# A change to a kernel

A Trainium2 kernel in Tile. Each change is traced through the code before it is run; then its result is given, and at the end why.

## The inputs

From the reference program:

~~~python
kernel_name = 'mk_gnn_resnorm_d2_gnn_r32_04fd47'
~~~

The reference program's inputs, by name, type and shape:

~~~text
x: float32 [3125, 128]
src: int32 [100000]
dst: int32 [100000]
edge_attr_16: float32 [100000, 16]
edge_type_4: int32 [100000]
L0_gnn_W: float32 [128, 128]
L0_gnn_b: float32 [128]
L1_gnn_rel_emb: float32 [4, 8]
L1_gnn_W_l: float32 [4, 128, 512]
L1_gnn_b_l: float32 [4, 512]
L1_gnn_W_r: float32 [4, 128, 512]
L1_gnn_b_r: float32 [4, 512]
L1_gnn_W_e: float32 [4, 24, 512]
L1_gnn_att: float32 [4, 4, 128]
L1_gnn_bias: float32 [4, 128]
L1_gnn_gate: float32 [4]
L1_gnn_g1: float32 [128]
L1_gnn_bt1: float32 [128]
L1_gnn_g2: float32 [128]
L1_gnn_bt2: float32 [128]
L1_gnn_Wf1: float32 [128, 256]
L1_gnn_bf1: float32 [256]
L1_gnn_Wf2: float32 [256, 128]
L1_gnn_bf2: float32 [128]
~~~

## The kernel

This version passes the check below. Parts that the changes do not touch are left out, as marked.

~~~python
from contextlib import ExitStack
import concourse.bass as bass
import concourse.tile as tile
from concourse import mybir
from concourse.bass import ds
from concourse.masks import make_identity
from concourse._compat import with_exitstack
F32 = mybir.dt.float32
I32 = mybir.dt.int32
U16 = mybir.dt.uint16
BF16 = mybir.dt.bfloat16
AF = mybir.ActivationFunctionType
OP = mybir.AluOpType
AX = mybir.AxisListType
ENG = mybir.EngineType
PSUM = bass.MemoryType.PSUM
DRAM = bass.MemoryType.DRAM
P = 128
N = 3125
E = 100000
F = 128
R = 4
H = 4
HC = H * F
DE = 16
DR = 8
NB = P - DE
NBLK = -(-N // NB)
NK = NBLK * R
EP = 125
EJ = E // EP
NCH = 4
CJ = EJ // NCH
NT = (E + NK * (P - 1)) // P
NTC = -(-NT // P)
PW = 2 + DE
TW = HC + H
BIG = 1.0e30
EPS = 1.0e-5
SLOPE = 0.2
# ... lines 41 to 43 left out
def general(ctx: ExitStack, tc: tile.TileContext, a, out):
    nc = tc.nc
    NLAST = N - (NBLK - 1) * NB
    consts = ctx.enter_context(tc.tile_pool(name="consts", bufs=1))
    dram = ctx.enter_context(tc.tile_pool(name="dram", bufs=1, space=DRAM))
# ... lines 49 to 53 left out
    def bcast(src, n, parts):
        return bass.AP(tensor=src.tensor, offset=src.offset, ap=[[0, parts], [1, n]])
    ident = consts.tile([P, P], F32, name="ident")
    make_identity(nc, ident)
    iota_nb = consts.tile([P, NB], F32, name="iota_nb")
    nc.gpsimd.iota(iota_nb, pattern=[[1, NB]], base=0, channel_multiplier=0,
                   allow_small_or_imprecise_dtypes=True)
    ones = consts.tile([P, P], F32, name="ones")
# ... lines 62 to 69 left out
    with tc.tile_pool(name="srt", bufs=1) as srt, tc.tile_pool(name="srt2", bufs=3) as srt2, \
            tc.tile_pool(name="srtp", bufs=1, space=PSUM) as srtp:
# ... lines 72 to 86 left out
        nc.gpsimd.iota(lt_i, pattern=[[1, EP]], base=0, channel_multiplier=-1)
        nc.vector.tensor_scalar(lt, lt_i, 0.0, None, op0=OP.is_gt)
        tcol = srt.tile([P, NTC], F32, name="tcol")
        nc.gpsimd.iota(tcol, pattern=[[P, NTC]], base=0, channel_multiplier=1,
                       allow_small_or_imprecise_dtypes=True)
# ... lines 92 to 100 left out
        nc.vector.scalar_tensor_tensor(key_b, blk, float(R), typ_i, op0=OP.mult, op1=OP.add)
# ... lines 102 to 137 left out
        base = srt.tile([EP, NCH, NK], F32, name="base")
# ... lines 139 to 168 left out
        for keep, of in ((keep0, blk_i), (keep1, key_f)):
# ... lines 170 to 196 left out
    edges = ctx.enter_context(tc.tile_pool(name="edges", bufs=1))
    sp = edges.tile([P, NT, PW], F32, name="sp")
    nc.sync.dma_start(sp, sorted_d.rearrange("(p t) w -> p t w", p=P))
    def src_of(t):
        return bass.IndirectOffsetOnAxis(ap=sp[:, t, 0:1].bitcast(I32), axis=0)
    h_all = edges.tile([NB, NBLK, F], F32, name="h_all")
    with tc.tile_pool(name="l0c", bufs=1) as l0c, tc.tile_pool(name="l0", bufs=4) as l0, \
            tc.tile_pool(name="l0p", bufs=4, space=PSUM) as l0p:
# ... lines 205 to 214 left out
        accp = l0.tile([NB, F + 1], F32, name="acc0")
# ... lines 216 to 225 left out
            acc = l0.tile([NB, F + 1], F32, name="acc0")
# ... lines 227 to 240 left out
    with tc.tile_pool(name="m0c", bufs=1) as m0c, tc.tile_pool(name="m0", bufs=3) as m0, \
            tc.tile_pool(name="m0p", bufs=2, space=PSUM) as m0p:
# ... lines 243 to 250 left out
            xb = m0.tile([NB, F], F32, name="xb")
# ... lines 252 to 282 left out
    l1c = ctx.enter_context(tc.tile_pool(name="l1c", bufs=1))
    wl = l1c.tile([F, R, TW], F32, name="wl")
# ... lines 285 to 289 left out
    with tc.tile_pool(name="tbc", bufs=1) as tbc, tc.tile_pool(name="tb", bufs=2) as tb, \
            tc.tile_pool(name="tbp", bufs=2, space=PSUM) as tbp:
        wr = tbc.tile([F, R, TW], F32, name="wr")
# ... lines 293 to 295 left out
        cw = tbc.tile([DR + 2, R, HC], F32, name="cw")
# ... lines 297 to 299 left out
        cr = tbc.tile([DR + 2, R], F32, name="cr")
# ... lines 301 to 303 left out
        cb = tbc.tile([NB, R, TW], F32, name="cb")
        for r in range(R):
            cp = tbp.tile([NB, HC], F32, name="xp")
# ... lines 307 to 309 left out
        def with_att(w, n):
            for r in range(R):
                tmp = tb.tile([P, HC], F32, name="tmp")
# ... lines 313 to 322 left out
        for b in range(NBLK):
            htp = tbp.tile([F, NB], F32, name="htp")
            nc.tensor.transpose(htp, h_all[:, b], ident[:NB, :NB])
            ht = tb.tile([F, NB], F32, name="ht")
            nc.scalar.activation(ht, htp, AF.Copy)
            row = tb.tile([NB, R, TW], F32, name="row")
            xa = tbp.tile([NB, R, H], F32, name="xa")
            for r in range(R):
                xp = tbp.tile([NB, HC], F32, name="xp")
# ... lines 332 to 336 left out
    with tc.tile_pool(name="at", bufs=3) as at, tc.tile_pool(name="atp", bufs=1, space=PSUM) as atp:
# ... lines 338 to 343 left out
        def stage_a(t):
# ... lines 345 to 349 left out
            k = nc.values_load(key_i[0:1, t:t + 1], engines=[ENG.SP], min_val=0, max_val=NK - 1,
                               skip_runtime_bounds_check_because="clamped when computed")
# ... lines 352 to 365 left out
        def stage_c(t):
            d = T[t]
            r = nc.values_load(rel_i[0:1, t:t + 1], engines=[ENG.PE, ENG.DVE], min_val=0, max_val=R - 1,
                               skip_runtime_bounds_check_because="masked when computed")
# ... lines 370 to 384 left out
        def stage_d(t):
# ... lines 386 to 389 left out
            tm = at.tile([NB, H], F32, name="tm")
# ... lines 391 to 394 left out
            me = at.tile([NB, H], F32, name="meff")
# ... lines 396 to 415 left out
        def stage_f(t):
# ... lines 417 to 420 left out
            dn = atp.tile([NB, H], F32, name="sm", bufs=2)
# ... lines 422 to 438 left out
    with tc.tile_pool(name="fc", bufs=1) as fc, tc.tile_pool(name="fw", bufs=1) as fw, \
            tc.tile_pool(name="fp", bufs=2, space=PSUM) as fp:
        def row(name, n, parts=NB):
# ... lines 442 to 472 left out
        for b in range(NBLK):
            ag = fw.tile([NB, R, TW], F32, name="ag")
            for r in range(R):
                k = b * R + r
                lk = nc.values_load(last1_i[0:1, k:k + 1], engines=[ENG.SP], min_val=0, max_val=NT,
                                    skip_runtime_bounds_check_because="a tile's index or NT by construction")
# ... lines 479 to 507 left out
            tmp = fw.tile([NB, F], F32, name="tmp")
# ... lines 509 to 513 left out
        for b in range(NBLK):
# ... lines 515 to 518 left out
            tp = fp.tile([F, NB], F32, name="hm")
# ... lines 520 to 555 left out
W = 12
WW = 16
UQ, UP = 80, 152
WA = 32
WQ = 64
# ... lines 561 to 566 stand in the diff
NP = 3200
NB2 = NP // P
NPW = NP + WQ
XW = HC + H
RW = 4 * P + 2
LO = -1.0e28
class Ordered:
    def __init__(self, tc, engine):
        self.tc, self.engine, self.last = tc, engine, None
    def __getattr__(self, name):
# ... lines 577 to 580 left out
                self.tc.add_manual_dep(ins.ins, self.last,
                                       mybir.DependencyInfo(mybir.DependencyClass.NoSync, mybir.DependencyReason.DATA),
                                       reason="order of issue")
            self.last = ins.ins.name
            return ins
# ... lines 586 to 591 stand in the diff
@with_exitstack
def gnn_kernel(ctx: ExitStack, tc: tile.TileContext, a, out):
    nc = tc.nc
    fp_ = ctx.enter_context(tc.tile_pool(name="flag", bufs=1))
    flag = fp_.tile([1, 1], I32, name="flag")
    windows(tc, a, out, flag)
    v = nc.values_load(flag[0:1, 0:1], min_val=0, max_val=1,
                       skip_runtime_bounds_check_because="a comparison's result")
# ... lines 600 to 602 left out
def windows(ctx: ExitStack, tc: tile.TileContext, a, out, flag):
    nc = tc.nc
    cst = ctx.enter_context(tc.tile_pool(name="cst", bufs=1))
    dram = ctx.enter_context(tc.tile_pool(name="fdram", bufs=1, space=DRAM))
    S = {}
    seg_d = S["seg_d"] = dram.tile([TT, P], BF16, name="seg_d")
    rm_d = S["rm_d"] = dram.tile([TT, RW], BF16, name="rm_d")
    fl_d = dram.tile([3, TT], F32, name="fl_d")
    eam_d = dram.tile([NQ, P, 512], F32, name="eam_d")
    xl_d = dram.tile([NP * R, XW], F32, name="xl_d")
    xr_d = dram.tile([NP * R * 2, HC], F32, name="xr_d")
# ... lines 614 to 620 stand in the diff
    tk = S["tk"] = cst.tile([16, 2 * TT], BF16, name="tk")
    ns2 = S["ns2"] = cst.tile([16, 2 * TT], BF16, name="ns2")
    iw = cst.tile([P, P], F32, name="iw")
    pid = cst.tile([P, 1], I32, name="pid")
# ... lines 625 to 631 stand in the diff
    make_identity(nc, ident)
    nc.gpsimd.iota(iw, pattern=[[1, P]], base=0, channel_multiplier=0, allow_small_or_imprecise_dtypes=True)
    nc.gpsimd.iota(pid, pattern=[[0, 1]], base=0, channel_multiplier=1)
    nc.gpsimd.iota(ir, pattern=[[1, R]], base=0, channel_multiplier=0, allow_small_or_imprecise_dtypes=True)
    def bcast(src, n, parts):
        return bass.AP(tensor=src.tensor, offset=src.offset, ap=[[0, parts], [1, n]])
    def of_tile(t, col):
        return bass.IndirectOffsetOnAxis(ap=col[:, t:t + 1], axis=0)
    xr_n = xr_d.rearrange("(n k) c -> n k c", k=2 * R)
    def node(t, eng):
        return nc.values_load(d0_i[0:1, t:t + 1], engines=[eng], min_val=0, max_val=N - 1,
                              skip_runtime_bounds_check_because="a node's number")
    def onehot8(pool, g, w, ve=nc.vector):
# ... lines 645 to 648 left out
    def ints(pool, name, op, v, op2=None, v2=None):
        t = pool.tile([P, 1], I32, name=name)
        nc.vector.tensor_scalar(t, pid, v, v2, op0=op, op1=op2) if op2 else \
            nc.vector.tensor_scalar(t, pid, v, None, op0=op)
        f = pool.tile([P, 1], F32, name=name + "f")
        nc.vector.tensor_copy(f, t)
# ... lines 655 to 664 stand in the diff
        with tc.tile_pool(name="pr", bufs=1) as pr, tc.tile_pool(name="prp", bufs=2, space=PSUM) as prp:
            n0 = (TC - 1) * TR * P
            full = (E - n0) // P
            def rows(name, key, pad, eng):
                t = pr.tile([TR, TC, P], I32, name=name)
                nc.vector.memset(t[:, TC - 1], pad)
# ... lines 671 to 676 left out
            def floats(name, t):
                f = pr.tile([TR, TC, P], F32, name=name)
                nc.vector.tensor_copy(f, t)
                return f
            def to_e(dst_t, f):
                for c0, c1 in ((0, 4), (4, TC)):
                    tp = prp.tile([P, 4, TR], F32, name="tp")
                    for c in range(c0, c1):
# ... lines 685 to 690 stand in the diff
            thr = pr.tile([1, NQ], F32, name="thr")
            nc.vector.memset(thr, 0.0)
# ... lines 693 to 706 stand in the diff
            for i, e in enumerate((0, P - 1)):
                fp_ = prp.tile([TC, TR], F32, name="fp_")
                nc.tensor.transpose(fp_, dst[:, :, e], ident[:TR, :TR])
                nc.vector.tensor_copy(fl[:, i], fp_)
            ti = pr.tile([TC, TR], F32, name="ti")
            nc.gpsimd.iota(ti, pattern=[[1, TR]], base=0, channel_multiplier=TR,
                           allow_small_or_imprecise_dtypes=True)
# ... lines 714 to 716 left out
            for k, t1 in ((2, 4 * UP), (4, 4 * UQ)):
                v0 = w0.rearrange("c (a k) -> c a k", k=k)
                df, mk = (kd[:, i].rearrange("c (a k) -> c a k", k=k) for i in range(2))
                nc.vector.tensor_scalar(kd[:, 1], ti, float(t1), None, op0=OP.is_lt)
                nc.vector.tensor_tensor(df, v0[:, :, 0:1].to_broadcast([TC, TR // k, k]), v0, op=OP.subtract)
                nc.vector.tensor_mul(df, df, mk)
                nc.vector.tensor_add(w0, w0, kd[:, 0])
            nc.sync.dma_start(fl_d.rearrange("i (c p) -> c i p", p=TR), fl)
            rfl = pr.tile([16, 3, TT], F32, name="rfl")
# ... lines 726 to 731 stand in the diff
            nc.vector.tensor_tensor(loc, dst, wt.unsqueeze(2).to_broadcast([TR, TC, P]), op=OP.subtract)
            to_e(loc_e, loc)
            lastt = E // P
            assert E - lastt * P == 32
            nc.vector.memset(loc_e[32:64, lastt:], -1.0)
# ... lines 737 to 745 stand in the diff
            nc.vector.scalar_tensor_tensor(seg, loc, float(R), typ, op0=OP.mult, op1=OP.add)
            nc.sync.dma_start(seg_d.rearrange("(c p) e -> p c e", p=TR), seg)
            rm = pr.tile([TR, TC, RW], BF16, name="rm")
            b, k, f, l = (rm[:, :, o:o + P] for o in (0, P + 2, 2 * P + 2, 3 * P + 2))
            nc.vector.memset(k[:, :, 0:1], 0.0)
            nc.vector.tensor_tensor(k[:, :, 1:], dst[:, :, 1:], dst[:, :, :P - 1], op=OP.is_equal)
# ... lines 752 to 755 left out
            nc.vector.tensor_tensor(src, dst, dst[:, :, 0:1].to_broadcast([TR, TC, P]), op=OP.is_equal)
            nc.vector.tensor_tensor(f, src, nsr.unsqueeze(2).to_broadcast([TR, TC, P]), op=OP.mult)
            nc.vector.tensor_tensor(l, dst, dst[:, :, P - 1:].to_broadcast([TR, TC, P]), op=OP.is_equal)
            nc.sync.dma_start(rm_d.rearrange("(c p) x -> p c x", p=TR), rm)
            nc.vector.tensor_tensor(src[:, :, 1:], dst[:, :, 1:], dst[:, :, :P - 1], op=OP.is_lt)
            nc.vector.tensor_reduce(bad[:TR, 0:1], src[:, :, 1:], AX.XY, OP.add)
# ... lines 762 to 781 stand in the diff
            nc.vector.tensor_scalar(flag, bs, 0.0, None, op0=OP.is_gt)
            lk = pr.tile([16, TT, 2], F32, name="lk")
            nc.vector.memset(lk[:, 0, 0:1], 0.0)
            nc.vector.tensor_tensor(lk[:, 1:, 0], rF[:, 1:], rL[:, :TT - 1], op=OP.is_equal)
            nc.vector.tensor_tensor(lk[:, :, 1], rF, rL, op=OP.is_equal)
            lkf = lk.rearrange("p t i -> p (t i)")
            nc.vector.tensor_scalar(tb[:, :2 * TT], lkf, 1.0, BIG, op0=OP.subtract, op1=OP.mult)
            nc.vector.memset(tb[:, 2 * TT:], -BIG)
            nc.vector.tensor_copy(tk, lkf)
            nsv = ns2.rearrange("p (t i) -> p t i", i=2)
            nc.vector.memset(nsv[:, :, 1], 1.0)
            nc.vector.tensor_scalar(nsv[:, :, 0], lk[:, :, 1], -1.0, 1.0, op0=OP.mult, op1=OP.add)
        with tc.tile_pool(name="m0c", bufs=1) as m0c, tc.tile_pool(name="l0", bufs=2) as l0, \
                tc.tile_pool(name="l0e", bufs=1) as l0e, tc.tile_pool(name="m0", bufs=2) as m0, \
# ... lines 796 to 803 stand in the diff
            def bank():
# ... lines 805 to 817 stand in the diff
                for i in range(2):
                    for r in range(R):
                        p0 = r * 2 * DE + i * DE
                        sp.dma_start(we[p0:p0 + DE], a["L1_gnn_W_e"][r, 0:DE, :])
                        sp.dma_start(attr[p0:p0 + DE], bcast(a["L1_gnn_att"][r], HC, DE))
                sp.dma_start(arow, a["L1_gnn_att"].rearrange("r h c -> (r h) c"))
            def load_table_weights():
                sp.dma_start(w0, a["L0_gnn_W"])
# ... lines 826 to 833 stand in the diff
                act.activation(weh, we, AF.Copy)
                ve.tensor_sub(wel, we, weh.bitcast(F32))
                ve.tensor_mul(attr, attr, we)
                v2 = l0e.tile([P, H], F32, name="v2")
                ve.tensor_reduce(v2, attr.rearrange("p (h c) -> p h c", h=H), AX.X, OP.add)
                ve.tensor_scalar(v2, v2, SLOPE, None, op0=OP.mult)
# ... lines 840 to 843 left out
                for i in range(2):
                    ve.tensor_copy(vw[:, i, 16 * i:16 * i + 16].rearrange("p (h r) -> p h r", r=R),
                                   v2.unsqueeze(2).to_broadcast([P, H, R]))
                    for h in range(H):
                        ve.tensor_scalar(attw[:, h, i, 16 * i + 4 * h:16 * i + 4 * h + 4],
                                         atp_.rearrange("p (r h) -> p h r", r=R)[:, h], 1.0 - SLOPE, None, op0=OP.mult)
            def places():
                fbv = fb.rearrange("p (u i) -> p u i", i=4)
                i4 = l0e.tile([P, 4], F32, name="i4")
                ve.tensor_scalar(i4, iw[:, :4], p5, None, op0=OP.is_equal)
                ve.tensor_scalar(rv, fbv[:, :, 0], -1.0, p31, op0=OP.mult, op1=OP.add)
# ... lines 855 to 930 stand in the diff
            def turned(u):
                mp, m = bank(), X.pop(("em", u))
                for q in range(4):
                    pe.transpose(mp[:, q], m[:, q].rearrange("p r x -> p (r x)"), ident)
                em = X["emt", u] = l0.tile([P, 4, P], F32R, name="emt", bufs=4)
                act.activation(em, mp, AF.Copy)
            def keep(u):
                sp.dma_start(eam_d[u], X.pop(("emt", u)).bitcast(F32).rearrange("p q e -> p (q e)"))
            def sums0(u):
                o = X.pop(("oh", u))
                sg = l0p.tile([P, F + 1], F32, name="sg")
                for i in range(4):
                    t = 4 * u + i
# ... lines 944 to 951 stand in the diff
            def out0(u):
                g, q = X.pop(("sgs", u)), X.pop(("ohq", u))
                fo = X["fo", u] = l0p.tile([P, 2, WQ], F32, name="fo")
                pe.matmul(fo[:, 0], g[:, :F], q, start=True, stop=True)
                pe.matmul(fo[:, 1], g[:, F:].to_broadcast([P, P]), q, start=True, stop=True)
# ... lines 957 to 963 stand in the diff
                d = {}
                def new(name, shape, bufs=3, dt=F32):
# ... lines 966 to 980 stand in the diff
                    z = new("z0", [P, F])
                    ve.scalar_tensor_tensor(z, mw[:, :F], dg, b0, op0=OP.mult, op1=OP.add)
                    ve.tensor_scalar_min(new("ng", [P, F]), z, 0.0)
                    ve.tensor_scalar(z, z, 0.0, -1.0, op0=OP.max, op1=OP.add)
                    ve.tensor_add(z, z, d["xb"])
# ... lines 986 to 993 left out
                def scaled():
                    mv = d["mv"]
                    ve.reciprocal(mv[:, 1:2], mv[:, 1:2])
                    ve.tensor_scalar(new("y0", [P, F]), d["z0"], mv[:, 0:1], mv[:, 1:2],
                                     op0=OP.subtract, op1=OP.mult)
                def turn():
                    sp.dma_start(h_d[b], d["y0"])
# ... lines 1001 to 1025 stand in the diff
                at_step(s + 3, "ve", stats)
# ... lines 1027 to 1064 stand in the diff
            tc.tile_pool(name="atp", bufs=1, space=PSUM) as atp:
        p64, p16 = ints(ac, "p64", OP.logical_shift_right, 1), ints(ac, "p16", OP.bitwise_and, 15)
        p4, pi = ints(ac, "p4", OP.bitwise_and, 3), ints(ac, "pi", OP.logical_shift_right, 5)
        pu = ints(ac, "pu", OP.logical_shift_right, 2, OP.bitwise_and, 4)
        ph = ints(ac, "ph", OP.logical_shift_right, 2, OP.bitwise_and, 3)
# ... lines 1070 to 1072 left out
        nc.vector.scalar_tensor_tensor(pqh, pq, float(H), ph, op0=OP.mult, op1=OP.add)
# ... lines 1074 to 1078 left out
        tps = atp.tile([16, P], F32, name="row", bufs=2)
# ... lines 1080 to 1096 left out
        RG, EG = 3, 2 * GT
# ... lines 1098 to 1105 left out
        Q, G = {}, {}
        pe, ve, act, pool, sp = (Ordered(tc, e) for e in (nc.tensor, nc.vector, nc.scalar, nc.gpsimd, nc.sync))
# ... lines 1108 to 1110 left out
        def load_rows(u):
# ... lines 1112 to 1114 left out
            d["sg"] = at.tile([P, 512], BF16, name="sg", bufs=3)
            sv = S["seg_d"][u * 4:u * 4 + 4, :]
            sp.dma_start(d["sg"], bass.AP(tensor=sv.tensor, offset=sv.offset, ap=[[0, P], [1, 512]]))
            if u % 2 == 0:
                g = G[u // 2] = {}
                g["rm"] = at.tile([P, RW], BF16, name="rm", bufs=5)
                rv_ = S["rm_d"][u * 4:u * 4 + 8, :]
# ... lines 1122 to 1132 left out
        def load(u):
            d = Q[u]
            d["xl"] = at.tile([P, 4, XW], F32, name="xl", bufs=10)
            for i in range(4):
                pool.indirect_dma_start(out=d["xl"][:, i], out_offset=None, in_=xl_d,
                                        in_offset=of_tile(u * 4 + i, S["xli_e"]))
# ... lines 1139 to 1169 left out
        def score_edges(u):
            d, g = Q[u], G[u // 2]
            if u % 2 == 0:
                g["row"] = atp.tile([P, P], F32, name="row", bufs=2)
# ... lines 1174 to 1186 left out
            ve.tensor_tensor_scan(m, b, d["row"], -BIG, op0=OP.add, op1=OP.max)
# ... lines 1188 to 1216 left out
        def ends_p(g):
            d = G[g]
            d["xp"] = atp.tile([16, GT, 4], F32, name="sm_p")
            pe.matmul(d["xp"], hrsel, d["x"], start=True, stop=True)
        def ends(g):
            xp = G[g]["xp"]
# ... lines 1223 to 1228 left out
        def joint(g):
            c0, n = g * 2 * GT, min(WJ, 2 * TT - g * 2 * GT)
            k0 = g % RG * EG
# ... lines 1232 to 1362 left out
    with tc.tile_pool(name="fc", bufs=1) as fc, tc.tile_pool(name="fw", bufs=3) as fw, \
            tc.tile_pool(name="fp", bufs=2, space=PSUM) as fp:
# ... lines 1365 to 1407 left out
            tmp = fw.tile([P, F], F32, name="tmp")
# ... lines 1409 to 1473 left out
~~~

## The check

Each version is built for the chip and then run in the instruction-level simulator with its race detector on. The run must end, and the outputs must be finite and agree with the reference within bounds. A version can fail by a data race, a semaphore race, a deadlock, NaN or inf, wrong values, a read of memory that it has not written, or a refusal by the build. The simulator fills memory that was never written with NaN and refuses most reads of bytes that still belong to an earlier tile. Tile gives a tile its slot at its first write; tiles of one tag take their slots in the order in which the code first writes them, while other ready work may be reordered; a deadlock over slots is found when the kernel is built.

## Change 1, to the kernel above

~~~diff
--- before.py
+++ after.py
@@ -561,6 +561,7 @@
 TT = 784
 TR = 112
 TC = TT // TR
+ER = 56
 GT = 8
 NGR = TT // GT
 NQ = TT // 4
@@ -586,6 +587,9 @@
         return issue
 def behind(b):
     return min(NQ, -(-int(TT * (P * (b + 1) / N) ** 0.5 + 6) // 4))
+UD, ND, SHI = 52, 240, NB2
+def counted(u):
+    return 8 if u < 24 else 12
 def windows_of(u):
     k = 4 if u < UQ else 2 if u < UP else 1
     return [(i, k) for i in range(0, 4, k)]
@@ -614,7 +618,7 @@
     h_d = dram.tile([NB2, P, F], F32, name="fh_d")
     ident = cst.tile([P, P], F32, name="f_ident")
     loc_e = cst.tile([P, TT], BF16, name="loc_e")
-    xli_e = S["xli_e"] = cst.tile([P, TT], I32, name="xli_e")
+    src_e = S["xli_e"] = cst.tile([P, TT], I32, name="src_e")
     typ_e = cst.tile([P, TT], BF16, name="typ_e")
     d0_i = S["d0_i"] = cst.tile([1, TT], I32, name="d0_i")
     tb = S["tb"] = cst.tile([16, 2 * TT + 1], BF16, name="tb")
@@ -625,7 +629,7 @@
     ir = cst.tile([P, R], F32, name="ir")
     attw = cst.tile([P, H, 2, WA], F32, name="attw")
     vw = cst.tile([P, 2, WA], F32, name="vw")
-    tng = cst.tile([P, TT, R], BF16, name="tng")
+    tm = tng = cst.tile([P, TT, R], BF16, name="tmr")
     rv = cst.tile([P, NQ], F32, name="rv")
     weh = cst.tile([P, HC], F32R, name="weh")
     wel = cst.tile([P, HC], F32R, name="wel")
@@ -655,10 +659,12 @@
         return f
     with tc.tile_pool(name="l0c", bufs=1) as l0c:
         acc0 = l0c.tile([P, 2, NPW], F32, name="acc0")
-        src_e = l0c.tile([P, TT], I32, name="src_e")
-        XG = 24
+        XG, TD = 24, 4 * UD
         xg = l0c.tile([P, XG, F + 1], F32, name="xg")
         nc.vector.memset(xg[:, :, F:], 1.0)
+        dc_i = l0c.tile([1, UD], I32, name="dc_i")
+        ic = l0c.tile([P, 12 * SHI], BF16, name="ic")
+        il = l0c.tile([P, P], BF16, name="il")
         pool = Ordered(tc, nc.gpsimd)
         def gather(t):
             pool.indirect_dma_start(out=xg[:, t % XG, :F], out_offset=None, in_=a["x"], in_offset=of_tile(t, src_e))
@@ -685,6 +691,9 @@
                         nc.tensor.transpose(tp[:, c - c0], f[:, c], ident[:TR, :TR])
                     nc.vector.tensor_copy(dst_t[:, c0 * TR:c1 * TR].rearrange("p (c t) -> p c t", t=TR),
                                           tp[:, :c1 - c0])
+            icf = pr.tile([P, 12 * SHI], F32, name="icf")
+            nc.gpsimd.iota(icf, pattern=[[1, 12 * SHI]], base=-200, channel_multiplier=0,
+                           allow_small_or_imprecise_dtypes=True)
             srci = rows("srci", "src", 0, nc.scalar)
             dsti = rows("dsti", "dst", N - 1, nc.sync)
             typi = rows("typi", "edge_type_4", R, nc.scalar)
@@ -693,14 +702,16 @@
             for b in range(NB2):
                 if behind(b) < NQ:
                     nc.vector.memset(thr[:, behind(b):behind(b) + 1], float(P * (b + 1)))
-            bad = pr.tile([P, 8], F32, name="bad")
+            bad = pr.tile([P, 11], F32, name="bad")
             nc.vector.memset(bad, 0.0)
             ones = pr.tile([P, 1], F32, name="ones")
             nc.vector.memset(ones, 1.0)
             nc.vector.memset(acc0, 0.0)
+            nc.vector.tensor_copy(ic, icf)
+            nc.vector.tensor_copy(il, iw)
             src = floats("src", srci)
             to_e(src_e, src)
-            for t in range(XG):
+            for t in range(TD, TD + XG):
                 gather(t)
             dst = floats("dst", dsti)
             fl = pr.tile([TC, 3, TR], F32, name="fl")
@@ -726,6 +737,7 @@
             nc.sync.dma_start(rfl.rearrange("p i t -> p (i t)"),
                               bass.AP(tensor=fl_d.tensor, offset=fl_d.offset, ap=[[0, 16], [1, 3 * TT]]))
             rF, rL, rB = (rfl[:, i] for i in range(3))
+            rF4, rL4 = (x[0:1].rearrange("p (u i) -> p u i", i=4) for x in (rF, rL))
             wt = prp.tile([TR, TC], F32, name="fp_")
             nc.tensor.transpose(wt, w0, ident[:TC, :TC])
             loc = pr.tile([TR, TC, P], F32, name="loc")
@@ -737,9 +749,9 @@
             nc.vector.memset(loc_e[64:, lastt:], -1.0)
             nc.vector.memset(loc_e[:, lastt + 1:], -1.0)
             nc.vector.tensor_copy(d0_i, rB[0:1])
+            nc.vector.tensor_scalar_min(dc_i, rF4[:, :UD, 0], float(ND - 1))
             typ = floats("typ", typi)
             to_e(typ_e, typ)
-            tm = l0c.tile([P, TT, R], BF16, name="tmr")
             nc.vector.tensor_tensor(tm, typ_e.unsqueeze(2).to_broadcast([P, TT, R]),
                                     ir.unsqueeze(1).to_broadcast([P, TT, R]), op=OP.is_equal)
             seg = pr.tile([TR, TC, P], BF16, name="seg")
@@ -762,20 +774,24 @@
             sj = pr.tile([1, TT], F32, name="sj")
             def count(j, n):
                 nc.vector.tensor_reduce(bad[0:1, j:j + 1], sj[:, :n], AX.X, OP.add)
-            rF4, rL4 = (x[0:1].rearrange("p (u i) -> p u i", i=4) for x in (rF, rL))
             for j, (w, x, y) in enumerate((
                     (W, rF[0:1], rL[0:1]), (WQ - WW + 1, rF4[:, :, 0], rF4[:, :, 3]),
                     (WW, rF4[:, :UQ, 0], rL4[:, :UQ, 3]), (WW, rF[0:1, 4 * UQ:4 * UP:2], rL[0:1, 4 * UQ + 1:4 * UP:2]))):
                 n = x.shape[1]
                 nc.vector.scalar_tensor_tensor(sj[:, :n], x, float(w - 1), y, op0=OP.add, op1=OP.is_lt)
                 count(1 + j, n)
+            for u0, u1, j in ((0, 24, 8), (24, UD, 9)):
+                nc.vector.scalar_tensor_tensor(sj[:, :u1 - u0], rF4[:, u0:u1, 0], float(counted(u0) - 1),
+                                               rL4[:, u0:u1, 3], op0=OP.add, op1=OP.is_lt)
+                count(j, u1 - u0)
+            nc.vector.tensor_scalar(bad[0:1, 10:11], rL[0:1, TD - 1:TD], float(ND - 1), None, op0=OP.is_gt)
             nc.vector.tensor_tensor(sj[:, :TT - 1], rF[0:1, 1:], rL[0:1, :TT - 1], op=OP.is_lt)
             count(5, TT - 1)
             nc.vector.tensor_tensor(sj[:, :NGR - 2], rF[0:1, 2 * GT::GT], rL[0:1, GT - 1:TT - 2 * GT:GT], op=OP.is_le)
             count(6, NGR - 2)
             nc.vector.tensor_tensor(sj[:, :NQ], rF4[:, :, 0], thr, op=OP.is_lt)
             count(7, NQ)
-            bp = prp.tile([1, 8], F32, name="bp", bufs=1)
+            bp = prp.tile([1, 11], F32, name="bp", bufs=1)
             nc.tensor.matmul(bp, ones, bad, start=True, stop=True)
             bs = pr.tile([1, 1], F32, name="bs")
             nc.vector.tensor_reduce(bs, bp, AX.X, OP.add)
@@ -796,8 +812,6 @@
                 tc.tile_pool(name="l0p", bufs=1, space=PSUM) as l0p, \
                 tc.tile_pool(name="m0p", bufs=1, space=PSUM) as m0p:
             pe, ve, act, sp = (Ordered(tc, e) for e in (nc.tensor, nc.vector, nc.scalar, nc.sync))
-            one = l0e.tile([1, 1], F32, name="one")
-            nc.vector.memset(one, 1.0)
             jobs = {}
             def at_step(s, eng, f):
                 jobs.setdefault((s, eng), []).append(f)
@@ -805,13 +819,20 @@
                 return l0p.tile([P, 4, P], F32, name="mp")
             we, attr = (m0.tile([P, HC], F32, name="xf") for _ in range(2))
             arow = l0e.tile([R * H, F], F32, name="arow")
-            fb = l0e.tile([P, TT], F32, name="fb")
             w0 = m0c.tile([F, F], F32, name="w0")
             b0 = m0c.tile([P, F], F32, name="b0")
             wl = m0c.tile([F, R, XW], F32, name="wl")
             wr = m0c.tile([F, R, HC], F32, name="wr")
-            cl = m0c.tile([P, R, XW], F32, name="cl")
-            cb = m0c.tile([P, R, HC], F32, name="cb")
+            fb = wl.rearrange("p r w -> p (r w)")[:, :TT]
+            cbl = m0c.tile([4, R, XW], F32R, name="cbl")
+            two = m0c.tile([4, 2, P], F32R, name="two")
+            ones = l0e.tile([P, P], F32, name="fones")
+            nc.vector.memset(ones, 1.0)
+            p2 = l0e.tile([4, 2], F32, name="p2")
+            nc.vector.tensor_scalar(p2[:, 0:1], pid[0:4], 2, None, op0=OP.is_lt)
+            nc.vector.tensor_scalar(p2[:, 1:2], pid[0:4], 2, None, op0=OP.is_ge)
+            for i in range(2):
+                nc.vector.tensor_scalar(two[:, i], ones[0:4], p2[:, i:i + 1], None, op0=OP.mult)
             cr = l0e.tile([DR + 1, R], F32, name="cr")
             nc.vector.memset(cr, 1.0)
             def load_edge_weights():
@@ -826,8 +847,6 @@
                 sp.dma_start(b0, bcast(a["L0_gnn_b"], F, P))
                 sp.dma_start(wl[:, :, :HC], a["L1_gnn_W_l"].rearrange("r f h -> f r h"))
                 sp.dma_start(wr, a["L1_gnn_W_r"].rearrange("r f h -> f r h"))
-                sp.dma_start(cl[:, :, :HC], bass.AP(tensor=a["L1_gnn_b_l"].tensor, offset=a["L1_gnn_b_l"].offset,
-                                                    ap=[[0, P], [HC, R], [1, HC]]))
                 with nc.allow_non_contiguous_dma(reason="32 values"):
                     sp.dma_start(cr[0:DR, :], a["L1_gnn_rel_emb"].rearrange("r d -> d r"))
             def edge_weights():
@@ -855,76 +874,94 @@
                 for i in range(4):
                     ve.scalar_tensor_tensor(rv, fbv[:, :, i], i4[:, i:i + 1], rv, op0=OP.mult, op1=OP.add)
             def rows_of_sources():
-                ve.tensor_scalar_min(xli_e, typ_e, float(R - 1))
-                ve.scalar_tensor_tensor(xli_e, src_e, R, xli_e, op0=OP.mult, op1=OP.add)
                 ve.tensor_scalar(tng, tm, 1.0, BIG, op0=OP.subtract, op1=OP.mult)
-            def linear_weights(r, w):
+                ve.tensor_scalar_min(typ_e, typ_e, float(R - 1))
+                ve.scalar_tensor_tensor(src_e, src_e, R, typ_e, op0=OP.mult, op1=OP.add)
+            def halves(r, p0, row):
+                n = row.shape[-1]
+                hi = m0.tile([1, 2, XW], F32R, name="xh")
+                act.activation(hi[:, 0, :n], row, AF.Copy)
+                ve.tensor_sub(hi[:, 1, :n], row, hi[:, 0, :n].bitcast(F32))
+                for i in range(2):
+                    sp.dma_start(cbl[p0 + i:p0 + i + 1, r, :n].bitcast(F32), hi[:, i, :n].bitcast(F32))
+            def linear_weights(r):
                 def f():
                     at_ = m0.tile([P, HC], F32, name="xf")
                     sp.dma_start(at_, bcast(a["L1_gnn_att"][r], HC, P))
-                    tmp = m0.tile([P, HC], F32, name="tmp", bufs=1)
-                    ve.tensor_mul(tmp, w[:, r, :HC], at_)
-                    ve.tensor_reduce(w[:, r, HC:XW], tmp.rearrange("p (h c) -> p h c", h=H), AX.X, OP.add)
-                    ve.tensor_scalar(w[:, r, HC:XW], w[:, r, HC:XW], SLOPE, None, op0=OP.mult)
+                    row = m0.tile([1, XW], F32, name="xlr", bufs=3)
+                    sp.dma_start(row[:, :HC], bcast(a["L1_gnn_b_l"][r], HC, 1))
+                    for w in (wl[:, r], row):
+                        n = w.shape[0]
+                        tmp = m0.tile([P, HC], F32, name="tmp", bufs=1)
+                        ve.tensor_mul(tmp[:n], w[:, :HC], at_[:n])
+                        ve.tensor_reduce(w[:, HC:XW], tmp[:n].rearrange("p (h c) -> p h c", h=H), AX.X, OP.add)
+                        ve.tensor_scalar(w[:, HC:XW], w[:, HC:XW], SLOPE, None, op0=OP.mult)
+                    halves(r, 0, row)
                 return f
             def constant(r):
                 def f():
                     cw = m0.tile([P, HC], F32, name="xf")[:DR + 1]
                     sp.dma_start(cw[0:DR], a["L1_gnn_W_e"][r, DE:DE + DR, :])
                     sp.dma_start(cw[DR:DR + 1], bcast(a["L1_gnn_b_r"][r], HC, 1))
-                    cp = bank().rearrange("p a b -> p (a b)")
-                    pe.matmul(cp, cr[:, r:r + 1].to_broadcast([DR + 1, P]), cw, start=True, stop=True)
-                    act.activation(cb[:, r], cp, AF.Copy)
+                    cp = bank().rearrange("p a b -> p (a b)")[0:1]
+                    pe.matmul(cp, cr[:, r:r + 1], cw, start=True, stop=True)
+                    halves(r, 2, cp)
                 return f
             p5, p31 = ints(l0e, "p5", OP.logical_shift_right, 5), ints(l0e, "p31", OP.bitwise_and, 31)
-            for i, f in enumerate([edge_weights, rows_of_sources] +
-                                  [linear_weights(r, w) for r in range(R) for w in (wl, cl)] +
+            for i, f in enumerate([edge_weights] +
+                                  [linear_weights(r) for r in range(R)] +
                                   [constant(r) for r in range(R)]):
-                at_step(4 + i, "ve", f)
+                at_step(3 + i, "ve", f)
             ees, erows = {}, {}
             def load_chunk(c):
-                rows = erows[c] = l0e.tile([TR, P * DE], F32, name="earow")
+                rows = erows[c] = l0e.tile([ER, P * DE], F32, name="earow")
                 v = a["edge_attr_16"].rearrange("e d -> (e d)")
                 w = P * DE
-                o = c * TR * w
-                full = min(TR, (E * DE - o) // w)
-                if full < TR:
+                o = c * ER * w
+                full = min(ER, (E * DE - o) // w)
+                if full < ER:
                     ve.memset(rows, 0.0)
                 sp.dma_start(rows[:full], v[o:o + full * w].rearrange("(p x) -> p x", x=w))
-                if full < TR:
+                if full < ER:
                     rest = E * DE - o - full * w
                     sp.dma_start(rows[full:full + 1, :rest],
                                  v[o + full * w:E * DE].rearrange("(q x) -> q x", q=1))
             def turn_chunk(c, k0):
                 if k0 == 0:
-                    ees[c] = l0.tile([P, TR, 2, DE], F32, name="ee")
+                    ees[c] = l0.tile([P, ER, 2, DE], F32, name="ee")
                 rv_, ee = erows[c].rearrange("p (e d) -> p d e", d=DE), ees[c]
-                tp = bank()[:, :, :TR]
+                tp = bank()[:, :, :ER]
                 for k in range(4):
-                    pe.transpose(tp[:, k], rv_[:, k0 + k], ident[:TR, :TR])
+                    pe.transpose(tp[:, k], rv_[:, k0 + k], ident[:ER, :ER])
                 hi = ee[:, :, 0, k0:k0 + 4]
                 tv = tp.rearrange("p k t -> p t k")
                 act.activation(hi.bitcast(F32R), tv, AF.Copy)
                 ve.tensor_sub(ee[:, :, 1, k0:k0 + 4], tv, hi)
-            QC = TR // 4
+            QC = ER // 4
+            NS = NQ - UD
+            def turned_by(s):
+                return min(NQ, (s + 1) * NQ // (NS - 4) + 1)
+            def step_of(u):
+                return next(s for s in range(NS) if turned_by(s) > u)
             load_chunk(0)
             sp.dma_start(fb, bcast(fl_d[2:3, :], TT, P))
+            places()
             load_edge_weights()
             load_table_weights()
             for k0 in range(0, DE, 4):
                 turn_chunk(0, k0)
-            for c in range(1, TC):
-                at_step(QC * (c - 1) + 3, "sp", lambda c=c: load_chunk(c))
+            for c in range(1, (TT // ER)):
+                at_step(step_of(QC * (c - 1) + 3), "sp", lambda c=c: load_chunk(c))
                 for k0 in range(0, DE, 4):
-                    at_step(QC * c - 9 + k0 // 2, "ve", lambda c=c, k0=k0: turn_chunk(c, k0))
+                    at_step(step_of(QC * c) - 7 + k0 // 4, "ve", lambda c=c, k0=k0: turn_chunk(c, k0))
             X = {}
             def onehot4(u):
                 o = X["oh", u] = l0.tile([P, 4, WA], F32, name="oh")
                 ve.tensor_tensor(o, loc_e[:, 4 * u:4 * u + 4].unsqueeze(2).to_broadcast([P, 4, WA]),
                                  iw[:, :WA].unsqueeze(1).to_broadcast([P, 4, WA]), op=OP.is_equal)
             def masked(u):
-                c, i0 = u // QC, u * 4 % TR
-                m = X["em", u] = l0.tile([P, 4, R, 2 * DE], F32, name="em", bufs=3)
+                c, i0 = u // QC, u * 4 % ER
+                m = X["em", u] = l0.tile([P, 4, R, 2 * DE], F32, name="em", bufs=4)
                 ev = ees[c][:, i0:i0 + 4].rearrange("p t s d -> p t (s d)")
                 ve.tensor_tensor(m, ev.unsqueeze(2).to_broadcast([P, 4, R, 2 * DE]),
                                  tm[:, u * 4:u * 4 + 4].unsqueeze(3).to_broadcast([P, 4, R, 2 * DE]), op=OP.mult)
@@ -944,8 +981,10 @@
                     pe.matmul(sg[i * WA:(i + 1) * WA], o[:, i], xg[:, t % XG], start=True, stop=True)
                     if t + XG < TT:
                         gather(t + XG)
+                X["sg", u] = sg
+            def out_copy(u):
                 g = X["sgs", u] = l0.tile([P, F + 1], F32, name="sgs")
-                act.activation(g, sg, AF.Copy)
+                act.activation(g, X.pop(("sg", u)), AF.Copy)
             def spread0(u):
                 q = X["ohq", u] = l0.tile([P, WQ], F32, name="ohq")
                 ve.tensor_scalar(q, iw[:, :WQ], rv[:, u:u + 1], None, op0=OP.is_equal)
@@ -957,7 +996,63 @@
             def add0(u):
                 n = node(4 * u, ENG.DVE)
                 ve.tensor_tensor(acc0[:, :, ds(n, WQ)], acc0[:, :, ds(n, WQ)], X.pop(("fo", u)), op=OP.add)
-            xl_v = xl_d.rearrange("(b p r) w -> b p (r w)", p=P, r=R)
+            A = l0e.tile([P, SHI, ND + 12], F32, name="A")
+            lo_f = l0e.tile([P, TD], F32, name="lo_f")
+            c_f = l0e.tile([P, TD], F32, name="c_f")
+            tmp_i = m0.tile([P, TD], I32, name="xf")
+            def count_columns():
+                ve.memset(A, 0.0)
+                ve.tensor_scalar(tmp_i, src_e[:, :TD], P - 1, None, op0=OP.bitwise_and)
+                ve.tensor_copy(lo_f, tmp_i)
+                ve.tensor_scalar(tmp_i, src_e[:, :TD], 7, None, op0=OP.logical_shift_right)
+                ve.tensor_copy(c_f, tmp_i)
+                for u0, u1 in ((0, 24), (24, UD)):
+                    c = c_f[:, 4 * u0:4 * u1]
+                    ve.tensor_scalar(c, c, float(counted(u0)), -200.0, op0=OP.mult, op1=OP.add)
+                ve.tensor_add(c_f, c_f, loc_e[:, :TD])
+            def count(u):
+                w = counted(u)
+                cn = l0p.tile([P, SHI, w], F32, name="dn")
+                for i in range(4):
+                    t = 4 * u + i
+                    ol = l0.tile([P, P], BF16, name="ol", bufs=4)
+                    ve.tensor_scalar(ol, il, lo_f[:, t:t + 1], None, op0=OP.is_equal)
+                    oc = l0.tile([P, SHI * w], BF16, name="oc", bufs=4)
+                    ve.tensor_scalar(oc, ic[:, :SHI * w], c_f[:, t:t + 1], None, op0=OP.is_equal)
+                    pe.matmul(cn.rearrange("p a b -> p (a b)"), ol, oc, start=(i == 0), stop=(i == 3))
+                X["cn", u] = cn
+            def count_add(u):
+                n = nc.values_load(dc_i[0:1, u:u + 1], engines=[ENG.DVE], min_val=0, max_val=ND - 1,
+                                   skip_runtime_bounds_check_because="a node's number, bounded")
+                v = A[:, :, ds(n, counted(u))]
+                ve.tensor_tensor(v, v, X.pop(("cn", u)), op=OP.add)
+            def x_block(b, s):
+                n = min(P, N - b * P)
+                xb = m0.tile([P, F], F32, name="xb", bufs=5)
+                if n < P:
+                    ve.memset(xb, 0.0)
+                sp.dma_start(xb[:n], a["x"][b * P:b * P + n, :])
+                return xb
+            def counted_sums(k):
+                if k == 0:
+                    X["dn"] = l0p.tile([P, 2, ND], F32, name="dn")
+                for i, w in enumerate((X.pop(("xc", k)), ones)):
+                    pe.matmul(X["dn"][:, i], w, A[:, k, :ND], start=(k == 0 and i == 0), stop=(k == SHI - 1 and i == 1),
+                              skip_group_check=True)
+                if k == SHI - 1:
+                    ve.tensor_tensor(acc0[:, :, :ND], acc0[:, :, :ND], X.pop("dn"), op=OP.add)
+            def x_load(k):
+                X["xc", k] = x_block(k, None)
+            C0 = 3
+            for u in range(UD):
+                at_step(C0 + u * 3 // 4, "count", u)
+            C1 = C0 + (UD - 1) * 3 // 4 + 2
+            for k in range(SHI):
+                at_step(C1 + k // 2 - 1, "sp", lambda k=k: x_load(k))
+                at_step(C1 + k // 2, "ve", lambda k=k: counted_sums(k))
+            C2 = C1 + SHI // 2 + 1
+            count_columns()
+            xl_v = xl_d.rearrange("(b p r) w -> b p r w", p=P, r=R)
             xr_v = xr_d.rearrange("(b p r s) w -> b p r (s w)", p=P, r=R, s=2)
             def block(b, s):
                 n = min(P, N - b * P)
@@ -966,15 +1061,12 @@
                     d[name] = m0.tile(shape, dt, name=name, bufs=bufs)
                     return d[name]
                 def take():
-                    xb = new("xb", [P, F])
-                    if n < P:
-                        ve.memset(xb, 0.0)
-                    sp.dma_start(xb[:n], a["x"][b * P:b * P + n, :])
+                    d["xb"] = x_block(b, s)
                     ve.tensor_copy(new("me", [P, 2, P], 2), acc0[:, :, b * P:(b + 1) * P])
                 def mean():
                     mw = m0p.tile([P, F + 1], F32, name="mw")
                     pe.matmul(mw[:, :F], d["me"][:, 0], w0, start=True, stop=True)
-                    pe.matmul(mw[:, F:], d["me"][0:1, 1], one, start=True, stop=True)
+                    pe.matmul(mw[:, F:], d["me"][0:1, 1], ones[0:1, 0:1], start=True, stop=True)
                     dg = new("dg", [P, 1])
                     ve.tensor_scalar_max(dg, mw[:, F:], 1.0)
                     ve.reciprocal(dg, dg)
@@ -1001,25 +1093,22 @@
                     htp = m0p.tile([P, F], F32, name="mw")
                     pe.transpose(htp, d["y0"], ident)
                     act.activation(new("ht", [P, F]), htp, AF.Copy)
-                def lin():
-                    xa = m0p.tile([P, R, H], F32, name="mw")
-                    for r in range(R):
-                        pe.matmul(xa[:, r], d["ht"], wl[:, r, HC:], start=True, stop=True)
-                    ve.tensor_add(new("xlr", [P, R, XW], 2)[:, :, HC:], xa, cl[:, :, HC:])
                 def table(r):
-                    xp = m0p.tile([P, HC], F32, name="xp", bufs=4)
-                    pe.matmul(xp, d["ht"], wl[:, r, :HC], start=True, stop=True)
-                    xq = m0p.tile([P, HC], F32, name="xp", bufs=4)
-                    pe.matmul(xq, d["ht"], wr[:, r], start=True, stop=True)
-                    ve.tensor_add(d["xlr"][:, r, :HC], xp, cl[:, r, :HC])
-                    d["xf", r] = m0.tile([P, HC], F32, name="xf")
-                    ve.tensor_add(d["xf", r], xq, cb[:, r])
-                    d["xh", r] = m0.tile([P, 2, HC], F32R, name="xh")
-                    act.activation(d["xh", r][:, 0], d["xf", r], AF.Copy)
-                def half(r):
-                    xh = d["xh", r]
-                    ve.tensor_sub(xh[:, 1], d["xf", r], xh[:, 0].bitcast(F32))
-                    sp.dma_start(xr_v[b][:, r], xh.bitcast(F32).rearrange("p s w -> p (s w)"))
+                    xp, xq = (m0p.tile([P, HC], F32, name="xp", bufs=3) for _ in range(2))
+                    xa = m0p.tile([P, H], F32, name="mw")
+                    for o, w, i, c in ((xp, wl[:, r, :HC], 0, cbl[:, r, :HC]), (xa, wl[:, r, HC:], 0, cbl[:, r, HC:]),
+                                       (xq, wr[:, r], 1, cbl[:, r, :HC])):
+                        pe.matmul(o, two[:, i], c, start=True, stop=False)
+                        pe.matmul(o, d["ht"], w, start=False, stop=True)
+                    xl = d["xl", r] = m0.tile([P, XW], F32, name="xlr", bufs=3)
+                    xh = d["xh", r] = m0.tile([P, 2, HC], F32R, name="xh")
+                    act.activation(xh[:, 0], xq, AF.Copy)
+                    act.activation(xl[:, :HC], xp, AF.Copy)
+                    act.activation(xl[:, HC:], xa, AF.Copy)
+                    ve.tensor_sub(xh[:, 1], xq, xh[:, 0].bitcast(F32))
+                def store(r):
+                    sp.dma_start(xl_v[b][:, r], d["xl", r])
+                    sp.dma_start(xr_v[b][:, r], d["xh", r].bitcast(F32).rearrange("p s w -> p (s w)"))
                 at_step(s, "ve", take)
                 at_step(s + 1, "ve", mean)
                 at_step(s + 2, "act", lambda: act.activation(d["ng"], d["ng"], AF.Exp))
@@ -1027,38 +1116,51 @@
                 at_step(s + 4, "act", lambda: act.activation(d["mv"][:, 1:2], d["mv"][:, 1:2], AF.Sqrt))
                 at_step(s + 5, "ve", scaled)
                 at_step(s + 6, "ve", turn)
-                at_step(s + 7, "ve", lin)
                 for r in range(R):
                     at_step(s + 7 + r, "ve", lambda r=r: table(r))
-                    at_step(s + 8 + r, "half", lambda r=r: half(r))
-                at_step(s + 12, "sp", lambda: sp.dma_start(xl_v[b], d["xlr"].rearrange("p r w -> p (r w)")))
+                    at_step(s + 8 + r, "sp", lambda r=r: store(r))
             for b in range(NB2):
-                block(b, behind(b) + 1)
-            places()
-            onehot4(0)
-            masked(0)
+                block(b, max(behind(b) - UD, C2 + 4 * b if b * P < ND else 0) + 1)
+            at_step(NS, "ve", rows_of_sources)
             last = max(s for s, _ in jobs)
+            for u in range(turned_by(0)):
+                masked(u)
+            onehot4(UD)
+            done = 0
             for s in range(last + 1):
-                for e in ("sp", "half"):
+                u = UD + s
+                for f in jobs.pop((s, "sp"), []):
+                    f()
+                if UD < u <= NQ:
+                    out_copy(u - 1)
+                new = list(range(done, turned_by(s))) if s < NS else []
+                for v in new:
+                    turned(v)
+                if UD < u <= NQ:
+                    out0(u - 1)
+                counts = jobs.pop((s, "count"), [])
+                if counts:
+                    count(counts[0])
+                if u + 1 < NQ:
+                    onehot4(u + 1)
+                done = max(done, turned_by(s)) if s < NS else done
+                if s + 1 < NS:
+                    for v in range(done, turned_by(s + 1)):
+                        masked(v)
+                for i, v in enumerate(counts):
+                    count_add(v)
+                    if i + 1 < len(counts):
+                        count(counts[i + 1])
+                if UD < u <= NQ:
+                    add0(u - 1)
+                for e in ("act", "ve"):
                     for f in jobs.pop((s, e), []):
                         f()
-                if s < NQ:
-                    turned(s)
-                if 0 < s <= NQ:
-                    keep(s - 1)
-                    out0(s - 1)
-                if s + 1 < NQ:
-                    onehot4(s + 1)
-                    masked(s + 1)
-                for e in ("ve", "act"):
-                    for f in jobs.pop((s, e), []):
-                        f()
-                if s < NQ:
-                    spread0(s)
-                if 0 < s <= NQ:
-                    add0(s - 1)
-                if s < NQ:
-                    sums0(s)
+                if u < NQ:
+                    spread0(u)
+                    sums0(u)
+                for v in new:
+                    keep(v)
     acc1 = ctx.enter_context(tc.tile_pool(name="ac1", bufs=1)).tile([P, NPW], F32, name="acc1")
     nc.vector.memset(acc1, 0.0)
     with tc.tile_pool(name="ac", bufs=1) as ac, tc.tile_pool(name="at", bufs=2) as at, \
~~~

### Trace

1. Hunks in order.
- Constants: ER=56, UD=52, ND=240, SHI=NB2=25. `counted(u)` is 8 below u=24, then 12.
- `src_e` moves to `cst` and also serves as S["xli_e"]. `tm` and `tng` become one tile, "tmr".
- `l0c` gains `dc_i` [1,52], `ic` [P,300] and `il`. The prologue gathers start at TD=208.
- `icf` is added, `bad` and `bp` grow to 11 columns, and three more validity checks are added.
- `one`, `fb`, `cl` and `cb` go. `fb` becomes a view of `wl`. New are `cbl` [4,R,516] F32R, `two`, `ones` and `p2`.
- `halves` is new; `linear_weights(r)` and `constant(r)` are rewritten. The `edge_weights` job is now at step 3.
- Edge chunks become 56 rows, with new `step_of` and `turned_by`.
- `sums0` is split, with `out_copy` added.
- Counting is new: `A` [P,25,252], `lo_f`, `c_f`, `tmp_i` (pool `m0`, name "xf"), and PSUM tag "dn".
- `block` and `table` are rewritten with bias matmuls, `lin` is removed, `store` is added and the main loop is rewritten.

2. Preparation. `src_e` is written by `to_e(src_e, src)` before `gather(t)` for t=208..231, which fill slots 208%24=16 up to 231%24=15. All 24 slots are distinct. The first `sums0` is u=52 at s=0, t=208, slot 16, so it matches. The last is u=195, t=783, and `if t + XG < TT` stops the refills.

3. Does overwriting `src_e` with r-scaled rows reach a gather? `rows_of_sources` sits at step NS=144, while the last gather is issued at s below 144. `count_columns` reads `src_e` before the loop. `tng` over `tm` in place: the last `masked` comes before s=144, so the overwrite follows it in the code and tile tracking orders the pair. Both close.

4. `rF4` is now defined before `dc_i` reads it. `rF4[:, :UD, 0]` has 52 elements, matching [1,52]. `bad` columns 8, 9 and 10 lie inside 11, and `bp` [1,11] matches.

5. `fb` view: R*XW = 2064 floats per partition, of which 784 are used. `places()` reads `fb`, and then `load_table_weights()` overwrites `wl`. The order in the code is DMA to `fb`, `places()`, table load, and Tile orders overlapping accesses. `p5` and `p31` are made before `places()` is called.

6. PSUM banks: `l0p` holds mp, sg, fo and dn, 4 banks. `m0p` holds mw 1 and xp 3. The total is 8. The largest "dn" is [P,2,240] at 1920 bytes, and cn is 25*12*4 = 1200 bytes. Each fits in one bank.

7. `counted_sums`: at k=0, i=0 `start` clears the bank's bits. At i=1 there is no `start`, so the disjoint columns 240..479 are overwritten on first touch. That is the first idiom for groups sharing a bank in the Trainium skill's PSUM page. The last count step is 3+38=41 and C1=43, so the single "dn" slot passes from counts to sums in order. Values in `ic` run from -200 to 99, exact in bf16.

8. Space. Savings are about 8256+8192 (cl, cb), 3136 (fb), 3136 (one index tile), 6272 (tm), 14336 (two ee slots) and 10320 (xlr), near 53 KiB. Additions are A 25200, cbl 8256, oc 2400, em 2048, lo_f and c_f 1664, and small tiles, about 44 KB. The sum shrinks.

9. Slots of "xf". `we, attr = (m0.tile([P, HC], F32, name="xf") for _ in range(2))`, with `m0` at bufs=2, take both slots. Their first writes are the DMAs in `load_edge_weights()`, called before the loop. Their readers are in `edge_weights`: `act.activation(weh, we, AF.Copy)`, `ve.tensor_sub(wel, we, ...)`, `ve.tensor_mul(attr, attr, we)` and the reduce. That function is called only through `at_step(3 + i, "ve", f)` with i=0, so at loop step s=3.

10. The third "xf" tile is `tmp_i = m0.tile([P, TD], I32, name="xf")`. Its first write is `ve.tensor_scalar(tmp_i, src_e[:, :TD], P - 1, ...)` in `count_columns()`, which is called before `for s in range(last + 1)`. In write order it is third, after `we` and `attr`, so it needs one of their slots.

11. Could that write simply wait until `edge_weights` has run? `ve` is `Ordered(tc, nc.vector)`. Each instruction issued through it gets `add_manual_dep(ins.ins, self.last, ...)`, tying it behind the previous one. (Lines 577 to 580 are left out, but the printed call and `self.last = ins.ins.name` show the chain.) `tmp_i`'s write comes earlier in the chain than `ve.tensor_sub(wel, we, ...)` and `ve.tensor_mul(attr, attr, we)`. So `tmp_i` needs `we` or `attr` released. The release of `we` needs that `tensor_mul`. The `tensor_mul` needs, through the chain, the write of `tmp_i`. `attr` is released later still. The cycle is closed.

12. Could reordering open it? `tmp_i` cannot be written ahead of `we`, because tiles of one tag are first written in code order. The DMA into `we` precedes it in the code. The old code had no "xf" write between the load and `edge_weights`; `linear_weights` came later. The cycle is new.

13. Bias rows. `halves(r, 0, row)` writes `cbl[0:2, r, :516]`. `halves(r, 2, cp)` has n=512, so rows 2 and 3 get only columns 0..511. `table` runs `pe.matmul(xa, two[:, 0], cbl[:, r, HC:], ...)` over all 4 rows. Rows 2 and 3 of columns 512..515 are never written under that name, and no memset of `cbl` is printed. Multiplying by zero does not hide a NaN there. This is a second fault, met only at run time.

14. Remaining: `turned_by(0)` = 196//140+1 = 2, so `masked(0)` and `masked(1)` precede the loop. "em" has 4 buffers, enough for two turned plus two new. `emt` has 4 and `keep` drains them each step.

15. Ranking: the unwritten corner of `cbl` would be refused in simulation. The "xf" slot cycle holds on every schedule and is met while the kernel is built, before any instruction runs. The forecast is a deadlock over slots: `tmp_i` waits for `we`, whose last Vector reader is queued behind `tmp_i`'s write.

Verdict before the run: it deadlocks (chance of passing: 3 in 100).

### Result

The version deadlocked.

~~~text
DeadlockException: Deadlock detected!
Tile xf_462 (needed by I-464, InstTensorScalarPtr from kernel.py::580) is waiting for a slot of tag 'xf' (without tag= or offset=, a tile's tag is its name) of pool 'm0' (bufs=2); all of that tag's slots are held by xf_372, xf_373.
If the tiles on a line above must be live at the same time, raise bufs= for their tag or give some of them another tag.
  line 1572, in kernel: with tile.TileContext(nc) as tc:
~~~

## Trying a fix

Steps 9 to 12 found this fault. `xf_462`, needed by `I-464`, is `tmp_i`; `xf_372` and `xf_373`, holding both slots of `m0` (bufs=2), are `we` and `attr`. The repair needs a slot that no later Vector reader holds. Step 13's unwritten corner of `cbl` is mended too.

~~~diff
--- before.py
+++ after.py
@@ -1000,5 +1000,5 @@
             lo_f = l0e.tile([P, TD], F32, name="lo_f")
             c_f = l0e.tile([P, TD], F32, name="c_f")
-            tmp_i = m0.tile([P, TD], I32, name="xf")
+            tmp_i = m0.tile([P, TD], I32, name="xh")
             def count_columns():
                 ve.memset(A, 0.0)
@@ -1097,7 +1097,7 @@
                     xp, xq = (m0p.tile([P, HC], F32, name="xp", bufs=3) for _ in range(2))
                     xa = m0p.tile([P, H], F32, name="mw")
-                    for o, w, i, c in ((xp, wl[:, r, :HC], 0, cbl[:, r, :HC]), (xa, wl[:, r, HC:], 0, cbl[:, r, HC:]),
+                    for o, w, i, c in ((xp, wl[:, r, :HC], 0, cbl[:, r, :HC]), (xa, wl[:, r, HC:], 0, cbl[0:2, r, HC:]),
                                        (xq, wr[:, r], 1, cbl[:, r, :HC])):
-                        pe.matmul(o, two[:, i], c, start=True, stop=False)
+                        pe.matmul(o, two[:c.shape[0], i], c, start=True, stop=False)
                         pe.matmul(o, d["ht"], w, start=False, stop=True)
                     xl = d["xl", r] = m0.tile([P, XW], F32, name="xlr", bufs=3)
~~~

Tag "xh" is empty before the loop; its next tile comes from `halves` at step 4, after both reads of `tmp_i`. Its slot is 2*516*4 = 4128 bytes against 832, so no space is added. The attention columns now contract only rows 0 and 1, both written to column 515; rows 2 and 3 had weight zero. Remaining risks are the space total, whose left-out tiles cannot be counted, and some slot or value fault that the deadlock hid. Chance of passing: 75 in 100.

The patched version passed the check.

The pass confirms that moving `tmp_i` out of the tag "xf" ends the deadlock over slots, and that the version fits in space; it was not run on a chip. The patch cures the fault and gives up no part of the change. The narrowed `xa` matmul passed only together with it, so no run shows that hunk alone was needed. A tile of its own in `l0e` would leave the tag "xf" alone too, for 832 more bytes per partition.

## Why change 1 failed

When all slots of a tag are held, a new tile's first write waits for the last use of a tile that holds one. If the last use of every holder is itself ordered behind that first write, no slot ever comes free. The rule comes from Tile's slot allocation and the `Ordered` chain. Before the change, the next "xf" tile after `we` and `attr` was `at_` in `linear_weights`, first written at a later loop step than `edge_weights`, so the readers stood ahead of it.

On a chip. The build stops while the instructions are being ordered, so no program exists and nothing reaches a chip.

The trace in hindsight. Steps 9 to 11 decided it and hold: both slots taken, a third tile of the tag written before the loop, and the readers behind it in the `ve` chain. Step 11 rested partly on the left-out lines of `Ordered`. The message names the waiting write and the two holders, which fits the step, but it does not print the chain.

Step 13's second fault holds by the printed lines, but no run met it: the first run stopped in the build, and the patched version reads only rows 0 and 1 of `cbl` for `xa`. The pass agrees with steps 2, 6 and 7 on gather slots, banks and the counting order.

To carry over. When a new tile reuses a tag, list the tiles that hold that tag's slots at its first write. If no slot is free, check that at least one holder can reach its last use without waiting for that write, also through a forced issue order such as `Ordered`.
